# A change to a kernel

A Trainium2 kernel in raw Bass. Each change is traced through the code before it is run; then its result is given, and at the end why.

## The inputs

From the reference program:

~~~python
kernel_name = 'mk_lm_tower_d1_tok_ids2048_r4_d1a29d'
~~~

The reference program's inputs, by name, type and shape:

~~~text
x: int32 [8, 512]
L0_tok_emb_table: float32 [50257, 128]
L0_tok_conv_w: float32 [128, 128, 3]
L0_tok_conv_b: float32 [128]
L0_tok_spos0: float32 [128, 128]
L0_tok_spos1: float32 [128, 128]
L0_attn_w_qkv: float32 [1536, 512]
L0_attn_w_proj: float32 [512, 512]
L0_ffn_gate_w: float32 [512, 8]
L0_ffn_w1: float32 [8, 512, 256]
L0_ffn_b1: float32 [8, 256]
L0_ffn_w2: float32 [8, 256, 512]
L0_ffn_b2: float32 [8, 512]
L0_ffn_shared_w1: float32 [512, 512]
L0_ffn_shared_b1: float32 [512]
L0_ffn_shared_w2: float32 [512, 512]
L0_ffn_shared_b2: float32 [512]
~~~

## The kernel

This version passes the check below. Parts that the changes do not touch are left out, as marked.

~~~python
from contextlib import ExitStack
import numpy as np
import concourse.bass as bass
from concourse import mybir
P = 128
ALU = mybir.AluOpType
ACT = mybir.ActivationFunctionType
AX = mybir.AxisListType.X
F32 = mybir.dt.float32
F16 = mybir.dt.float16
BF16 = mybir.dt.bfloat16
I32 = mybir.dt.int32
B, T = 8, 512
CH = 128
N = 4 * CH
C = T
H, DH = 16, 32
NT, KT = N // P, C // P
G, HG = 4, 4
E_, HID = 8, 256
SH = 512
# ... lines 22 to 32 left out
def build(nc, ids, emb, pe_tab, conv_w, conv_b, spos0, spos1, wqkv, wproj, gate_w, w1, b1, w2, b2,
          sw1, sb1, sw2, sb2, ident_in, mask_in, maskT_in, tri_in, lanes_in, out):
    h1_dram = nc.dram_tensor("h1_rows", [B * N, C], F32, kind="Internal").ap()
    x2_dram = nc.dram_tensor("x2_rows", [B * N, 2 * C], F16, kind="Internal").ap()
# ... lines 37 to 40 left out
def attention_phase(nc, ids, emb, pe_tab, conv_w, conv_b, spos0, spos1, wqkv, wproj,
                    ident_in, mask_in, maskT_in, h1_dram, x2_dram, qk_dram):
    ctx = ExitStack()
    with ctx:
        def sb(name, shape, dt):
            return ctx.enter_context(nc.sbuf_tensor(name, shape, dt))
        def ps(name, shape, dt):
            return ctx.enter_context(nc.psum_tensor(name, shape, dt))
        def sem(name):
            return ctx.enter_context(nc.semaphore(name))
# ... lines 51 to 121 left out
        loaded = sem("loaded")
# ... lines 123 to 129 left out
        def signal(name, per, giver):
            given[giver].append(sem(name))
            return given[giver][-1], per
# ... lines 133 to 192 left out
        def until(eng, signal, b, k):
            s, per = signal
            eng.wait_ge(s, b * per + k + 1)
            if eng in (nc.gpsimd, nc.sync) and not isinstance(b, int):
                eng.sem_inc(passed, 1)
# ... lines 198 to 323 left out
        def _(pool):
# ... lines 325 to 333 left out
            for t in range(B * NT):
                nc.gpsimd.indirect_dma_start(
                    out=emb_all[:, t, :], out_offset=None, in_=emb,
                    in_offset=bass.IndirectOffsetOnAxis(ap=idx[:, t:t + 1], axis=0)).then_inc(gathered, 16)
# ... lines 338 to 340 left out
            def to_integers(rows, asked, given_, b, rs):
                for r in rs:
                    until(pool, asked, b, r + 1)
                    nc.gpsimd.tensor_scalar(rows.xqi[:, r, :], rows.hc[:, r, :], ROUND, None,
                                            ALU.subtract).then_inc(given_[0], 1)
            def parts_of(b, n):
                g, w = n // 2, n % 2
                until(pool, part_step, b, n + 1)
                nc.gpsimd.tensor_tensor(parts[:, g // 2, w, 1, g % 2, :], qk32[:, w, :], parts[:, g // 2, w, 0, g % 2, :],
                                        ALU.subtract).then_inc(parts_ready[0], 1)
# ... lines 351 to 356 left out
            def group_at(b, g, back):
# ... lines 358 to 363 left out
                nc.gpsimd.tensor_tensor(mr2[:, :, :], mr[:, :, :], m, ALU.subtract).then_inc(max_step[0], 1)
# ... lines 365 to 377 left out
            def halves(b, r):
# ... lines 379 to 385 left out
                nc.gpsimd.tensor_tensor(x2p[:, r % 2, 1, :], x2[:, r, :], x2p[:, r % 2, 0, :],
                                        ALU.subtract).then_inc(x2p_ready[0], 1)
# ... lines 388 to 396 left out
        def _(act):
            start_at_one(act, "act")
            act.wait_ge(consts_set, 5)
            act.wait_ge(loaded, 16 * 11)
# ... lines 401 to 408 left out
            def tokens_at(b, hs):
# ... lines 410 to 416 left out
                if hs == 18:
                    full(b, T_CONV)
                    nc.scalar.activation(h[:, 2, PAD:], ps_f[:, :], ACT.Identity,
                                         bias=convb[:, 0:1]).then_inc(h_ready[0], 1)
# ... lines 421 to 425 left out
                if hs in (27, 28):
                    if hs == 27:
                        until(act, fvar_ready, b, 1)
                    for r in range(2 * hs - 54, 2 * hs - 52):
                        nc.scalar.activation(fr.hc[:, r, :], h[:, r, PAD:], ACT.Identity,
                                             bias=fr.negmean[:, r:r + 1]).then_inc(fc_ready[0], 1)
            def q_at(b, hs):
                if hs in (1, 2):
                    if hs == 1:
                        until(act, ff_ready, b, 1)
                    for r in range(2 * hs - 2, 2 * hs):
                        nc.scalar.activation(fr.hc[:, r, :], fr.hc[:, r, :], ACT.Copy, bias=ROUND,
                                             scale=fr.fscale[:, r:r + 1]).then_inc(fq_ready[0], 1)
# ... lines 439 to 450 left out
            def v_at(b, hs, tokens):
                if hs in range(1, 1 + NT):
# ... lines 453 to 458 left out
                    nc.scalar.activation(V[:, i, :], ps_f[:, :], ACT.Copy,
                                         scale=vstep[:, i:i + 1]).then_inc(v_ready[0], 1)
            def maxima_at(b, g, i, q):
                pass
            def group_at(b, g, back):
# ... lines 464 to 466 left out
                nc.scalar.copy(mT[:, :], ps_b[:, :].bitcast(F16)[:, 0:N]).then_inc(mT_ready[0], 1)
            def scores_at(b, k, q, tail=False):
# ... lines 469 to 474 left out
                nc.scalar.activation(pT[:, k % 2, 2 * q:2 * q + 2, 0:w], ps_s2[:, :, 0:w], ACT.Exp,
                                     scale=escale[:, 0:1]).then_inc(p_ready[0], 1)
            def back_at(b, hs, alone):
# ... lines 478 to 481 left out
                if hs in (8, 9):
                    if hs == 8:
                        until(act, bf_ready, b, 1)
                    for r in range(2 * hs - 16, 2 * hs - 14):
                        nc.scalar.activation(bk.hc[:, r, :], bk.hc[:, r, :], ACT.Copy, bias=ROUND,
                                             scale=bk.fscale[:, r:r + 1]).then_inc(bq_ready[0], 1)
# ... lines 488 to 492 left out
        def _(dve):
            start_at_one(dve, "dve")
            nw = [0]
            def wlink(ins):
                nw[0] += 1
                ins.then_inc(w_step, 1)
                dve.wait_ge(w_step, nw[0])
            dve.wait_ge(loaded, 16 * 11)
# ... lines 501 to 504 left out
            for t in range(2):
                nc.vector.tensor_reduce(wsum[:, t:t + 1], wstage[:, :, cols[t]], axis=mybir.AxisListType.XY,
                                        op=ALU.add, apply_absolute_value=True).then_inc(w_summed, 1)
# ... lines 508 to 518 left out
            dve.wait_ge(gathered, 16 * B * NT)
# ... lines 520 to 522 left out
            def less_maximum(b, use, src):
                nc.vector.tensor_reduce(cmax[:, :], src, axis=AX, op=ALU.max).then_inc(tok_step[0], 1)
                until(dve, tok_step, b, 3 * use + 1)
                nc.vector.tensor_tensor(xs[:, :, :], src, cmax[:, :].unsqueeze(2).to_broadcast([P, NT, CH]),
                                        ALU.subtract).then_inc(xs_ready[0], 1)
            def normalised(b, use):
                until(dve, ex_ready, b, use + 1)
                nc.vector.tensor_reduce(csum[:, :], xs[:, :, :], axis=AX, op=ALU.add).then_inc(tok_step[0], 1)
                until(dve, tok_step, b, 3 * use + 2)
                nc.vector.reciprocal(crec[:, :], csum[:, :]).then_inc(tok_step[0], 1)
# ... lines 533 to 538 left out
            def largest(b, rows, asked, rs):
                for r in rs:
                    until(dve, asked, b, r + 1)
                    last = nc.vector.tensor_reduce(rows.amax[:, r:r + 1], rows.hc[:, r, :], axis=AX, op=ALU.max,
                                                   apply_absolute_value=True)
                return last
            def statistic(b, rows, src, r, asked, n, step):
                until(dve, asked, b, n)
                nc.vector.bn_stats(rows.stats[:, r, :], src).then_inc(step[0], 1)
            def aggregate(b, rows, step, n, given_):
# ... lines 549 to 552 left out
                last.then_inc(step[0], 1)
                until(dve, step, b, n + 1)
                nc.vector.tensor_scalar(rows.negmean[:, :], rows.mv[:, :, 0], -1.0, None, ALU.mult)
                nc.vector.tensor_scalar(rows.vare[:, :], rows.mv[:, :, 1], EPS, None, ALU.add).then_inc(given_[0], 1)
            def tokens_at(b, hs):
                if hs == 15:
                    nc.vector.scalar_tensor_tensor(x_tm[:, :, :], emb_all[:, bass.ds(b * NT, NT), :],
                                                   float(np.sqrt(np.float32(CH))), pe_tm[:, :, :],
                                                   ALU.mult, ALU.add).then_inc(x_ready[0], 1)
# ... lines 562 to 581 left out
                if hs == 30:
# ... lines 583 to 588 left out
                    nc.vector.reciprocal(fr.arec[:, :], fr.aval[:, :]).then_inc(fr_step[0], 1)
# ... lines 590 to 624 left out
            def scores_at(b, s, q, tail=False):
                if s % NT == 0 and q == 1 and not (at_start(b) and s == 0):
                    seq, g = (b, s // NT) if s else (b - 1, G)
                    until(dve, pv_done, seq, NT * g)
                    nc.vector.reciprocal(rden[:, :], ps_den[:, :]).then_inc(norm_step[0], 1)
                    until(dve, norm_step, seq, g)
                    nc.vector.tensor_tensor(oT[:, g - 1, :], ps_o[:, :], rden[:, :], ALU.mult).then_inc(o_normed[0], 1)
            def back_at(b, hs, alone):
# ... lines 633 to 636 left out
                if hs == 7:
# ... lines 638 to 641 left out
                    nc.vector.reciprocal(bk.arec[:, :], bk.aval[:, :]).then_inc(bk_step[0], 1)
# ... lines 643 to 646 left out
                if hs in range(14, 14 + NT):
# ... lines 648 to 651 left out
                    nc.vector.scalar_tensor_tensor(h1[:, i, :], ps_b[:, :], bk.astep[:, i:i + 1], h1[:, i, :],
                                                   ALU.mult, ALU.add).then_inc(h1_ready[0], 1)
# ... lines 654 to 658 left out
                if hs in (20, 21):
# ... lines 660 to 663 left out
                    for r in range(2 * hs - 40, 2 * hs - 38):
                        nc.vector.tensor_scalar(x2[:, r, :], h1[:, r, :], bk.mv[:, r, 0:1], bk.rstd[:, r:r + 1],
                                                ALU.subtract, ALU.mult).then_inc(x2_ready[0], 1)
            sequences(dve, maxima_at, scores_at, v_at, q_at, tokens_at, back_at, group_at)
        @block.tensor
        def _(pe):
# ... lines 670 to 811 left out
            def back_at(b, hs, alone):
# ... lines 813 to 830 left out
                else:
                    i = u - B_PROJ
                    for k in range(KT):
                        last = nc.tensor.matmul(ps_b[:, :], bk.xqT[:, k, i * P:(i + 1) * P], wq[:, k, 3 * C:],
                                                start=(k == 0), stop=(k == KT - 1))
                last.then_inc(back_full[0], 1)
            sequences(pe, maxima_at, scores_at, v_at, q_at, tokens_at, back_at, group_at)
def ffn_phase(nc, ident_in, tri_in, lanes_in, gate_w, w1, b1, w2, b2, sw1, sb1, sw2, sb2, h1_dram, x2_dram, out):
    TT = B * N // P
    TILES = 2 * TT + E_
# ... lines 841 to 847 stand in the diff
    y_dram = nc.dram_tensor("expert_rows", [TILES * P, C], F32, kind="Internal").ap()
    ctx = ExitStack()
    with ctx:
        def sb(name, shape, dt):
            return ctx.enter_context(nc.sbuf_tensor(name, shape, dt))
        def sem(name):
            return ctx.enter_context(nc.semaphore(name))
# ... lines 855 to 861 left out
        ew = sb("f_ew", [P, E_, WROW], I32)
        sw1p = sb("f_sw1p", [P, KT, 2, SH], F16)
        sw2p = sb("f_sw2p", [P, FS, 2, C], F16)
        gwp = sb("f_gwp", [P, KT, 2, E_], F16)
        gws = sb("f_gws", [P, KT, E_], F32)
        sb1c = sb("f_sb1c", [P, FS], F32)
        sb2r = sb("f_sb2r", [P, C], F32)
        b2r = sb("f_b2r", [P, E_, C], F32)
        base = sb("f_base", [P, NT, C], F32)
# ... lines 871 to 886 stand in the diff
        act_h = sb("f_act", [P, 2, N], F32)
        gp = sb("f_gp", [P, FS, 2, N], F16)
        L = sb("f_L", [P, TT, E_], F32)
        eqs = sb("f_eqs", [P, TT, E_], F32)
# ... lines 891 to 918 left out
        wcur = big[:, 0:2 * WROW].bitcast(I32).rearrange("p (z w) -> p z w", z=2)
        ga = act_h[:, :, :].rearrange("p a n -> p (a n)").rearrange("p (z f n) -> p z f n", z=D, f=FE)
        gq = gp[:, 0:2, :, :].rearrange("p f a n -> p (f a n)").rearrange("p (z f a n) -> p z f a n", z=D, f=FE, a=2)
        yt = big[:, 4608:4608 + D * C].rearrange("p (z c) -> p z c", z=D)
        yg = ew[:, 0:5, :].rearrange("p e w -> p (e w)").bitcast(F32)[:, 0:D * 2 * C].rearrange(
            "p (z k c) -> p z k c", z=D, k=2)
        bt = h1t
        PS = ctx.enter_context(nc.psum_tensor("f_ps", [P, 8, 512], F32))
        loaded = sem("f_loaded")
        gated = sem("f_gated")
        set_up = sem("f_set_up")
        cast = sem("f_cast")
        passed = sem("f_passed")
        max_ready = sem("f_max_ready")
        all_max = sem("f_all_max")
# ... lines 934 to 939 stand in the diff
        route_dve = sem("f_route_dve")
        route_act = sem("f_route_act")
        given = {"pe": [], "act": [], "dve": [], "pool": [], "sp": []}
        def signal(name, per, giver):
            s = sem(name)
            if giver is None:
                return s, per, 0
            given[giver].append(s)
            return s, per, 1
        x2_loaded = signal("f_x2_loaded", 16, "sp")
        h1_loaded = signal("f_h1_loaded", 16, "sp")
        tr_done = signal("f_tr_done", KT, "pe")
# ... lines 952 to 954 left out
        lg_read = signal("f_lg_read", 1, "dve")
        up_done = signal("f_up_done", FS, "pe")
        gelu_done = signal("f_gelu_done", FS, "act")
        ghi_done = signal("f_ghi_done", FS, "pool")
        glo_done = signal("f_glo_done", FS, "dve")
        down_done = signal("f_down_done", NT, "pe")
# ... lines 961 to 966 stand in the diff
        c_tr = signal("c_tr", 1, "pe")
        c_xT = signal("c_xT", 1, "act")
        c_w1 = signal("c_w1", 1, "dve")
        c_w2 = signal("c_w2", 1, "dve")
        c_up = signal("c_up", 1, "pe")
        c_gelu = signal("c_gelu", 1, "act")
        c_hi = signal("c_hi", 1, "act")
        c_lo = signal("c_lo", 1, "dve")
        c_down = signal("c_down", 1, "pe")
        c_y = signal("c_y", 1, "dve")
# ... lines 977 to 982 left out
        def start_at_one(eng, giver):
            for s in given[giver]:
                eng.sem_inc(s, 1)
        def until(eng, signal, b, k):
            s, per, start = signal
            eng.wait_ge(s, b * per + k + start)
            if eng in (nc.gpsimd, nc.sync) and not isinstance(b, int):
                eng.sem_inc(passed, 1)
        def weights(row):
            w1v = row[:, 0:W1N // 2].bitcast(F16).rearrange("p (k a n) -> p k a n", k=KT, a=2)
            w2v = row[:, W1N // 2:(W1N + W2N) // 2].bitcast(F16).rearrange("p (f a n) -> p f a n", f=FE, a=2)
            b1v = row[:, (W1N + W2N) // 2:WROW].bitcast(F32)
            return w1v, w2v, b1v
        def tile(t, z):
            return t + z // D, z % D
        def in_steps(eng, step):
            for k in (-2, -1, 0):
                step(0, k, True, False)
            with eng.Fori(0, TILES // D - 1) as t:
                for k in range(1, D + 1):
                    step(t, k, False, False)
# ... lines 1004 to 1042 stand in the diff
                    sp.dma_start(y_dram[bass.ds((D * t + z) * P, P), :], yt[:, z, :]).then_inc(c_store[z][0], 16)
            until(sp, base_stored, B, 0)
            with sp.Fori(0, TT // D) as t:
                for z in range(D):
                    until(sp, d_store[z], t, 0)
                    sp.dma_start(bt[:, z, :], base_dram[bass.ds((D * t + z) * P, P), :]).then_inc(d_base[z][0], 16)
                for z in range(D):
                    until(sp, d_done[z], t, 1)
                    sp.dma_start(out[bass.ds((D * t + z) * P, P), :], bt[:, z, :]).then_inc(d_store[z][0], 16)
            for z in range(D):
                until(sp, c_store[z], TILES // D, 0)
                until(sp, d_store[z], TT // D, 0)
        @block.gpsimd
        def _(pool):
            start_at_one(pool, "pool")
            nc.gpsimd.iota(part[:, :], pattern=[[0, 1]], base=0, channel_multiplier=1,
# ... lines 1059 to 1077 stand in the diff
                nc.gpsimd.indirect_dma_start(
                    out=xg[:, z, :], out_offset=None, in_=x2_dram,
                    in_offset=bass.IndirectOffsetOnAxis(ap=now[:, z:z + 1], axis=0)).then_inc(c_gather[z][0], 16)
            pool.wait_ge(set_up, 3)
            pool.wait_ge(routed, 2)
            for z in range(D):
                gather(0, z)
            with pool.Fori(0, TILES // D) as t:
# ... lines 1086 to 1090 left out
            with pool.Fori(0, TT // D) as t:
                for z in range(D):
# ... lines 1093 to 1096 left out
                    for k in range(2):
                        nc.gpsimd.indirect_dma_start(
                            out=yg[:, z, k, :], out_offset=None, in_=y_dram,
                            in_offset=bass.IndirectOffsetOnAxis(ap=now2[:, z, k:k + 1], axis=0)
                        ).then_inc(d_gather[z][0], 16)
            for z in range(D):
                pool.wait_ge(c_gather[z][0], 16 * (TILES // D + 1))
        @block.scalar
# ... lines 1105 to 1132 stand in the diff
                until(act, c_tr, D * t, z + 1)
                nc.scalar.copy(xgT[:, z % 2, :, :, :].rearrange("p k a n -> p (k a n)"),
                               PS[:, z % 2, :].bitcast(F16)).then_inc(c_xT[0], 1)
            def gelus(t, z):
                expert = act.value_load(texp_i[0:1, bass.ds(D * t + z, 1)], min_val=0, max_val=E_ - 1)
# ... lines 1138 to 1148 stand in the diff
                if k >= -1 and (not last or k + 1 < D):
                    gelus(*tile(t, k + 1))
            act.wait_ge(routed, 2)
            in_steps(act, step)
        @block.vector
        def _(dve):
            start_at_one(dve, "dve")
            n = [0]
            def link(ins):
                n[0] += 1
                ins.then_inc(vstep, 1)
                dve.wait_ge(vstep, n[0])
# ... lines 1161 to 1226 stand in the diff
                return ap.unsqueeze(2).to_broadcast([P, TT, E_])
            for e in range(E_):
                nc.vector.memset(prior[:, e:e + 1], float(E_ - e)).then_inc(vstep, 1)
            n[0] += E_
            dve.wait_ge(vstep, n[0])
            pr = prior[:, :].unsqueeze(1).to_broadcast([P, TT, E_])
            for k, src in enumerate((L, L2)):
                link(nc.vector.tensor_reduce(v12[:, k, :], src[:, :, :], axis=AX, op=ALU.max))
                link(nc.vector.tensor_tensor(eqs[:, :, :], src[:, :, :], bc(v12[:, k, :]), ALU.is_equal))
# ... lines 1236 to 1240 left out
            nc.vector.tensor_tensor(dlt[:, :], v12[:, 1, :], v12[:, 0, :], ALU.subtract).then_inc(routed, 1)
            nc.vector.tensor_tensor(both[:, :, :], oh[:, 0, :, :], oh[:, 1, :, :], ALU.add).then_inc(route_dve, 1)
# ... lines 1243 to 1279 left out
            last.then_inc(route_dve, 1)
            link(nc.vector.tensor_tensor(tsel[:, :, 0:E_ - 1], lanes[:, 0:TILES].unsqueeze(2).to_broadcast([P, TILES, E_ - 1]),
                                         tend[:, tc, 0:E_ - 1].unsqueeze(1).to_broadcast([P, TILES, E_ - 1]), ALU.is_ge))
            link(nc.vector.tensor_reduce(texp[:, :], tsel[:, :, 0:E_ - 1], axis=AX, op=ALU.add))
            link(nc.vector.tensor_copy(texp_i[:, :], texp[:, :]))
            dve.wait_ge(route_pe, 2)
            link(nc.vector.tensor_copy(tok_f[:, :], PS[:, 2, 0:TILES]))
            link(nc.vector.scalar_tensor_tensor(tok_f[:, :], PS[:, 2, TILES:2 * TILES], float(P), tok_f[:, :], ALU.mult, ALU.add))
            nc.vector.tensor_copy(tok_i[:, 0:TILES], tok_f[:, :]).then_inc(routed, 1)
            dve.wait_ge(route_act, 1)
            link(nc.vector.tensor_scalar(gate[:, 0, :], exd[:, :], 1.0, None, ALU.add))
            link(nc.vector.reciprocal(gate[:, 0, :], gate[:, 0, :]))
            link(nc.vector.tensor_tensor(gate[:, 1, :], exd[:, :], gate[:, 0, :], ALU.mult))
# ... lines 1293 to 1312 stand in the diff
                if not last or k + 2 < D:
                    load_w(*tile(t, k + 2), 0, None if k < 0 else c_up, *tile(t, k))
                if k >= 0 and (not last or k < D):
                    low(*tile(t, k))
                if k >= 1:
                    rows(*tile(t, k - 1))
                if k >= -1 and (not last or k + 1 < D):
                    load_w(*tile(t, k + 1), 1, None if k < 1 else c_down, *tile(t, k - 1))
            in_steps(dve, step)
            with dve.Fori(0, TT // D) as t:
                for z in range(D):
                    until(dve, d_gather[z], t, 32)
                    until(dve, d_base[z], t, 16)
                    nc.vector.scalar_tensor_tensor(bt[:, z, :], yg[:, z, 0, :], gate[:, 0, bass.ds(D * t + z, 1)],
                                                   bt[:, z, :], ALU.mult, ALU.add).then_inc(d_acc[0], 1)
                    until(dve, d_acc, D * t, z + 1)
                    nc.vector.scalar_tensor_tensor(bt[:, z, :], yg[:, z, 1, :], gate[:, 1, bass.ds(D * t + z, 1)],
                                                   bt[:, z, :], ALU.mult, ALU.add).then_inc(d_done[z][0], 1)
        @block.tensor
        def _(pe):
            start_at_one(pe, "pe")
            PAIRS = ((0, 0), (0, 1), (1, 0))
# ... lines 1335 to 1341 stand in the diff
                        for a in range(2):
# ... lines 1343 to 1351 stand in the diff
                        for xa, wa in PAIRS:
                            last = nc.tensor.matmul(PS[:, 5, i * E_:(i + 1) * E_], xT[:, k, xa, i * P:(i + 1) * P],
                                                    gwp[:, k, wa, :], start=(m == 0), stop=(m == 3 * KT - 1))
                            m += 1
                last.then_inc(lg_done[0], 1)
                for f in range(FS):
                    if f == 1:
                        until(pe, lg_read, b, 1)
                    if f >= 2:
                        until(pe, gelu_done, b, f - 1)
                    m = 0
                    for k in range(KT):
                        for xa, wa in PAIRS:
                            last = nc.tensor.matmul(PS[:, 4 + f % 2, :], sw1p[:, k, wa, f * P:(f + 1) * P], xT[:, k, xa, :],
# ... lines 1366 to 1376 stand in the diff
                        for ga_, wa in PAIRS:
                            last = nc.tensor.matmul(PS[:, 6 + i % 2, :], gp[:, f, ga_, i * P:(i + 1) * P], sw2p[:, f, wa, :],
# ... lines 1379 to 1384 stand in the diff
            nc.tensor.matmul(PS[:, 1, 0:TT * E_], ones[:, :], te, start=True, stop=True).then_inc(route_pe, 1)
            pe.wait_ge(route_dve, 3)
            for m in range(2 * TT):
                last = nc.tensor.matmul(PS[:, 2, 0:2 * TILES], lo_hot[:, m, :], hi_hot[:, m, :, :].rearrange("p a m -> p (a m)"),
# ... lines 1389 to 1391 left out
            def turn(t, z):
                until(pe, c_gather[z], t, 16)
                for k in range(KT):
                    for a in range(2):
                        q = (2 * k + a) * P
                        last = nc.tensor.transpose(PS[:, z % 2, :].bitcast(F16)[:, q:q + P],
                                                   xg[:, z, a * C + k * P:a * C + (k + 1) * P], ident[:, :])
                last.then_inc(c_tr[0], 1)
# ... lines 1400 to 1424 left out
            def step(t, k, first, last):
                if not last or k + 2 < D:
                    turn(*tile(t, k + 2))
                if k >= -1 and (not last or k + 1 < D):
                    up(*tile(t, k + 1), k < 1)
                if k >= 1:
                    down(*tile(t, k - 1))
# ... lines 1432 to 1478 left out
~~~

## The check

Each version is built for the chip and then run in the instruction-level simulator with its race detector on. The run must end, and the outputs must be finite and agree with the reference within bounds. A version can fail by a data race, a semaphore race, a deadlock, NaN or inf, wrong values, a read of memory that it has not written, or a refusal by the build. The simulator fills memory that was never written with NaN and refuses most reads of bytes that still belong to an earlier tile. The race detector takes semaphore waits and drains, with what follows from them, as order. Queue order serves between TensorE's matmuls and transposes, except in the row-tile case below; on another engine it does not order a compute instruction's write after an earlier compute instruction's read, whatever the distance. It also counts as data races, when nothing orders them, two engines on one PSUM bank and 32-partition quadrant, reads included; two matmuls from different row tiles of one tiling mode into one bank and quadrant; and two Pool instructions in which different Q7 cores both read or both write the same 16 partitions, the cores being counted from each operand's start partition. A wait on an engine's compute instruction covers its earlier compute instructions. Most reads of SBUF or PSUM bytes last written under another tensor's name are refused, padding included.

## Change 1, to the kernel above

~~~diff
--- before.py
+++ after.py
@@ -841,7 +841,10 @@
     FS = SH // P
     FE = HID // P
     W1N, W2N = KT * 2 * HID, FE * 2 * C
-    WROW = (W1N + W2N) // 2 + FE
+    WB1 = (W1N + W2N) // 2
+    WDOWN, WHUP, WYDN = WB1 + FE, WB1 + FE + 1, WB1 + FE + 2
+    WROW = WB1 + FE + 3
+    assert B == E_
     D = 4
     TOP = 2.0 ** 10
     base_dram = nc.dram_tensor("base_rows", [B * N, C], F32, kind="Internal").ap()
@@ -871,16 +874,24 @@
         big = sb("f_big", [P, 8704], F32)
         lo_hot = big[:, 0:4096].bitcast(BF16).rearrange("p (n m) -> p n m", m=P)
         hi_hot = big[:, 4096:8704].bitcast(BF16).rearrange("p (n a m) -> p n a m", a=2, m=TILES)
-        wmax = sb("f_wmax", [P, 8], F32)
-        wall = sb("f_wall", [P, 8], F32)
-        wpow = sb("f_wpow", [P, 8], F32)
-        wup = sb("f_wup", [P, 8], F32)
-        wdown = sb("f_wdown", [P, 8], F32)
-        hb = sb("f_hb", [P, 2], F32)
-        hpow = sb("f_hpow", [P, 2], F32)
-        hup = sb("f_hup", [P, 2], F32)
-        hdn = sb("f_hdn", [P, 2], F32)
-        ydn = sb("f_ydn", [P, 2], F32)
+        wmax = sb("f_wmax", [P, 4], F32)
+        wall = sb("f_wall", [P, 4], F32)
+        wpow = sb("f_wpow", [P, 4], F32)
+        wup = sb("f_wup", [P, 4], F32)
+        wdown = sb("f_wdown", [P, 4], F32)
+        hb = sb("f_hb", [P, 1], F32)
+        hpow = sb("f_hpow", [P, 1], F32)
+        hup = sb("f_hup", [P, 1], F32)
+        hdn = sb("f_hdn", [P, 1], F32)
+        ydn = sb("f_ydn", [P, 1], F32)
+        emax = sb("f_emax", [P, 3], F32)
+        eall = sb("f_eall", [P, 3], F32)
+        epow = sb("f_epow", [P, 3], F32)
+        eup = sb("f_eup", [P, 3], F32)
+        edown = sb("f_edown", [P, 3], F32)
+        ehb = sb("f_ehb", [P, 1], F32)
+        ehup = sb("f_ehup", [P, 1], F32)
+        ehdn = sb("f_ehdn", [P, 1], F32)
         x2t = sb("f_x2t", [P, NT, 2 * C], F16)
         h1t = sb("f_h1t", [P, NT, C], F32)
         xT = sb("f_xT", [P, KT, 2, N], F16)
@@ -934,6 +945,7 @@
         vstep = sem("f_vstep")
         scaled = sem("f_scaled")
         high_ready = sem("f_high_ready")
+        b1_loaded = sem("f_b1_loaded")
         stage_free = sem("f_stage_free")
         routed = sem("f_routed")
         route_pe = sem("f_route_pe")
@@ -961,6 +973,13 @@
         h1b_done = signal("f_h1b_done", NT, "pool")
         base_done = signal("f_base_done", NT, "dve")
         base_stored = signal("f_base_stored", 16, "sp")
+        e_loaded = signal("e_loaded", 32, "sp")
+        e_max = signal("e_max", 1, "dve")
+        e_all = signal("e_all", 1, "pool")
+        e_step = signal("e_step", 8, "dve")
+        e_scaled = signal("e_scaled", 1, "dve")
+        e_high = signal("e_high", 2, "act")
+        e_low = signal("e_low", 1, "dve")
         c_now = signal("c_now", 1, "pool")
         d_now = signal("d_now", 1, "pool")
         c_gather = [signal("c_gather%d" % z, 16, None) for z in range(D)]
@@ -1004,39 +1023,50 @@
             for k in range(1, D + 1):
                 step(TILES // D - 1, k, False, True)
         block = ctx.enter_context(nc.Block())
-        stage = {0: big[:, 0:8192].rearrange("p (e k n) -> p e k n", e=E_, k=KT),
-                 1: big[:, 0:8192].rearrange("p (e f n) -> p e f n", e=E_, f=FE),
-                 2: big[:, 0:KT * SH].rearrange("p (k n) -> p k n", k=KT),
-                 3: big[:, KT * SH:KT * SH + FS * C].rearrange("p (f n) -> p f n", f=FS),
-                 4: gws[:, :, :]}
+        stage_sw1 = big[:, 0:KT * SH].rearrange("p (k n) -> p k n", k=KT)
+        stage_sw2 = big[:, KT * SH:KT * SH + FS * C].rearrange("p (f n) -> p f n", f=FS)
+        e0 = KT * SH + FS * C
+        stage_e = (big[:, e0:e0 + KT * HID].rearrange("p (k n) -> p k n", k=KT),
+                   big[:, e0 + KT * HID:e0 + KT * HID + FE * C].rearrange("p (f n) -> p f n", f=FE))
+        def in_turns(eng, turn):
+            turn(0, True, False)
+            with eng.Fori(1, B - 1) as b:
+                turn(b, False, False)
+            turn(B - 1, False, True)
         @block.sync
         def _(sp):
             start_at_one(sp, "sp")
             for dst, src in ((identf[:, :], ident_in), (trif[:, :], tri_in), (lanes[:, :], lanes_in),
                              (gws[:, :, :], gate_w.rearrange("(k p) e -> p k e", p=P)),
-                             (sb1c[:, :], sb1), (ew[:, :, WROW - FE:].bitcast(F32), b1),
+                             (sb1c[:, :], sb1),
+                             (stage_sw1, sw1.rearrange("(k p) n -> p k n", p=P)),
+                             (stage_sw2, sw2.rearrange("(f p) n -> p f n", p=P))):
+                sp.dma_start(dst, src).then_inc(loaded, 16)
+            def load_x2(b):
+                sp.dma_start(x2t[:, :, :],
+                             x2_dram[bass.ds(b * N, N), :].rearrange("(i p) c -> p i c", p=P)).then_inc(x2_loaded[0], 16)
+            load_x2(0)
+            for dst, src in ((ew[:, :, WB1:WB1 + FE].bitcast(F32), b1),
                              (sb2r[:, :], sb2.rearrange("(a n) -> a n", a=1).to_broadcast([P, C])),
                              (b2r[:, :, :].rearrange("p e n -> p (e n)"),
                               b2.rearrange("(a e) n -> a (e n)", a=1).to_broadcast([P, E_ * C]))):
-                sp.dma_start(dst, src).then_inc(loaded, 16)
-            for e in range(E_):
-                sp.dma_start(stage[0][:, e, :, :], w1[e, :, :].rearrange("(k p) n -> p k n", p=P)).then_inc(gated, 16)
-            sp.wait_ge(stage_free, 1)
-            for e in range(E_):
-                sp.dma_start(stage[1][:, e, :, :], w2[e, :, :].rearrange("(f p) n -> p f n", p=P)).then_inc(gated, 16)
-            sp.wait_ge(stage_free, 2)
-            sp.dma_start(stage[2], sw1.rearrange("(k p) n -> p k n", p=P)).then_inc(gated, 16)
-            sp.dma_start(stage[3], sw2.rearrange("(f p) n -> p f n", p=P)).then_inc(gated, 16)
-            with sp.Fori(0, B) as b:
-                until(sp, tr_done, b, 0)
-                sp.dma_start(x2t[:, :, :],
-                             x2_dram[bass.ds(b * N, N), :].rearrange("(i p) c -> p i c", p=P)).then_inc(x2_loaded[0], 16)
-                until(sp, base_done, b, 0)
+                sp.dma_start(dst, src).then_inc(b1_loaded, 16)
+            def turn(b, first, last):
+                if not first:
+                    until(sp, base_done, b - 1, NT)
                 sp.dma_start(h1t[:, :, :],
                              h1_dram[bass.ds(b * N, N), :].rearrange("(i p) c -> p i c", p=P)).then_inc(h1_loaded[0], 16)
+                if not first:
+                    until(sp, e_low, b - 1, 1)
+                sp.dma_start(stage_e[0], w1[bass.ds(b, 1), :, :].rearrange("o (k p) n -> p (o k) n", p=P)).then_inc(e_loaded[0], 16)
+                sp.dma_start(stage_e[1], w2[bass.ds(b, 1), :, :].rearrange("o (f p) n -> p (o f) n", p=P)).then_inc(e_loaded[0], 16)
+                if not last:
+                    until(sp, tr_done, b, KT)
+                    load_x2(b + 1)
                 until(sp, base_done, b, NT)
                 sp.dma_start(base_dram[bass.ds(b * N, N), :].rearrange("(i p) c -> p i c", p=P),
                              base[:, :, :]).then_inc(base_stored[0], 16)
+            in_turns(sp, turn)
             with sp.Fori(0, TILES // D) as t:
                 for z in range(D):
                     until(sp, c_y, D * t, z + 1)
@@ -1059,19 +1089,22 @@
                            allow_small_or_imprecise_dtypes=True).then_inc(set_up, 1)
             nc.gpsimd.memset(ones[:, :], 1.0).then_inc(set_up, 1)
             nc.gpsimd.memset(tok_i[:, TILES:], 0).then_inc(set_up, 1)
-            for k, (c0, c1) in enumerate(((0, 1), (1, 2), (2, 7))):
-                pool.wait_ge(max_ready, k + 1)
-                nc.gpsimd.partition_all_reduce(wall[:, c0:c1], wmax[:, c0:c1], P,
-                                               bass.bass_isa.ReduceOp.max).then_inc(all_max, 1)
-            pool.wait_ge(loaded, 16 * 8)
+            pool.wait_ge(max_ready, 1)
+            nc.gpsimd.partition_all_reduce(wall[:, :], wmax[:, :], P, bass.bass_isa.ReduceOp.max).then_inc(all_max, 1)
+            pool.wait_ge(b1_loaded, 16 * 3)
             pool.wait_ge(route_dve, 1)
-            with pool.Fori(0, B) as b:
+            def turn(b, first, last):
                 until(pool, h1_loaded, b, 16)
                 for f in range(FS):
                     nc.gpsimd.tensor_tensor(h1t[:, f, :], h1t[:, f, :], sb2r[:, :], ALU.add).then_inc(h1b_done[0], 1)
                     until(pool, gelu_done, b, f + 1)
-                    nc.gpsimd.tensor_scalar(gp[:, f, 0, :], act_h[:, f % 2, :], hup[:, 1:2], None,
+                    nc.gpsimd.tensor_scalar(gp[:, f, 0, :], act_h[:, f % 2, :], hup[:, 0:1], None,
                                             ALU.mult).then_inc(ghi_done[0], 1)
+                    if f == 1:
+                        until(pool, e_max, b, 1)
+                        nc.gpsimd.partition_all_reduce(eall[:, :], emax[:, :], P,
+                                                       bass.bass_isa.ReduceOp.max).then_inc(e_all[0], 1)
+            in_turns(pool, turn)
             def gather(t, z):
                 nc.gpsimd.tensor_copy(now[:, z:z + 1], tok_i[:, bass.ds(D * t + z, 1)]).then_inc(c_now[0], 1)
                 until(pool, c_now, D * t, z + 1)
@@ -1105,28 +1138,31 @@
         def _(act):
             start_at_one(act, "act")
             act.wait_ge(scaled, 1)
-            for e in range(E_):
-                nc.scalar.activation(weights(ew[:, e, :])[0][:, :, 0, :], stage[0][:, e, :, :], ACT.Copy,
-                                     scale=wup[:, 0:1]).then_inc(high_ready, 1)
-            act.wait_ge(scaled, 2)
-            for e in range(E_):
-                nc.scalar.activation(weights(ew[:, e, :])[1][:, :, 0, :], stage[1][:, e, :, :], ACT.Copy,
-                                     scale=wup[:, 1:2]).then_inc(high_ready, 1)
-            act.wait_ge(scaled, 3)
-            for dst, src, col in ((sw1p[:, :, 0, :], stage[2], 2), (sw2p[:, :, 0, :], stage[3], 3), (gwp[:, :, 0, :], stage[4], 4)):
+            for dst, src, col in ((gwp[:, :, 0, :], gws[:, :, :], 2), (sw1p[:, :, 0, :], stage_sw1, 0),
+                                  (sw2p[:, :, 0, :], stage_sw2, 1)):
                 nc.scalar.activation(dst, src, ACT.Copy, scale=wup[:, col:col + 1]).then_inc(high_ready, 1)
-            act.wait_ge(loaded, 16 * 8)
-            with act.Fori(0, B) as b:
+            def columns(b):
                 for k in (0, 2):
                     until(act, tr_done, b, k + 1)
                     nc.scalar.copy(xT[:, k, :, :].rearrange("p a n -> p (a n)"),
                                    PS[:, k, :].bitcast(F16)).then_inc(xT_even[0], 1)
+            def turn(b, first, last):
+                if first:
+                    columns(0)
                 for f in range(FS):
                     until(act, up_done, b, f + 1)
-                    if f >= 2:
+                    if f >= 2 or not first:
                         until(act, glo_done, b, f - 1)
                     nc.scalar.activation(act_h[:, f % 2, :], PS[:, 4 + f % 2, :], ACT.Gelu, bias=sb1c[:, f:f + 1],
-                                         scale=wdown[:, 2:3]).then_inc(gelu_done[0], 1)
+                                         scale=wdown[:, 0:1]).then_inc(gelu_done[0], 1)
+                if not last:
+                    columns(b + 1)
+                until(act, e_scaled, b, 1)
+                row = ew[:, bass.ds(b, 1), :].rearrange("p o w -> p (o w)")
+                for k in range(2):
+                    nc.scalar.activation(weights(row)[k][:, :, 0, :], stage_e[k], ACT.Copy,
+                                         scale=eup[:, k:k + 1]).then_inc(e_high[0], 1)
+            in_turns(act, turn)
             act.wait_ge(routed, 1)
             nc.scalar.activation(exd[:, :], dlt[:, :], ACT.Exp).then_inc(route_act, 1)
             def rows_out(t, z):
@@ -1138,11 +1174,12 @@
                 until(act, c_up, D * t, z + 1)
                 for f in range(FE):
                     last = nc.scalar.activation(ga[:, z, f, :], PS[:, 2 + z % 2, f * P:(f + 1) * P], ACT.Gelu,
-                                                bias=ew[:, bass.ds(expert, 1), WROW - FE + f].bitcast(F32),
-                                                scale=wdown[:, 0:1])
+                                                bias=ew[:, bass.ds(expert, 1), WB1 + f].bitcast(F32),
+                                                scale=ew[:, bass.ds(expert, 1), WDOWN].bitcast(F32))
                 last.then_inc(c_gelu[0], 1)
                 until(act, c_gelu, D * t, z + 1)
-                nc.scalar.activation(gq[:, z, :, 0, :], ga[:, z, :, :], ACT.Copy, scale=hup[:, 0:1]).then_inc(c_hi[0], 1)
+                nc.scalar.activation(gq[:, z, :, 0, :], ga[:, z, :, :], ACT.Copy,
+                                     scale=ew[:, bass.ds(expert, 1), WHUP].bitcast(F32)).then_inc(c_hi[0], 1)
             def step(t, k, first, last):
                 if not last or k + 2 < D:
                     rows_out(*tile(t, k + 2))
@@ -1161,66 +1198,90 @@
             def powers(src, pw):
                 link(nc.vector.tensor_scalar(pw, src, 2.0 ** -100, None, ALU.max))
                 link(nc.vector.tensor_scalar(pw.bitcast(I32), pw.bitcast(I32), 0x7F800000, None, ALU.bitwise_and))
-            def scales(k, c0, c1):
-                dve.wait_ge(all_max, k)
-                powers(wall[:, c0:c1], wpow[:, c0:c1])
-                link(nc.vector.reciprocal(wup[:, c0:c1], wpow[:, c0:c1]))
-                link(nc.vector.tensor_scalar(wup[:, c0:c1], wup[:, c0:c1], TOP, None, ALU.mult))
-                nc.vector.tensor_scalar(wdown[:, c0:c1], wpow[:, c0:c1], 1.0 / TOP, None, ALU.mult).then_inc(scaled, 1)
-            def largest(src, col, axis=mybir.AxisListType.XY):
-                return nc.vector.tensor_reduce(wmax[:, col:col + 1], src, axis=axis, op=ALU.max, apply_absolute_value=True)
-            dve.wait_ge(loaded, 16 * 8)
+            def largest(dst, src, axis=mybir.AxisListType.XY):
+                return nc.vector.tensor_reduce(dst, src, axis=axis, op=ALU.max, apply_absolute_value=True)
+            dve.wait_ge(loaded, 16 * 7)
             nc.vector.tensor_copy(ident[:, :], identf[:, :])
             nc.vector.tensor_copy(tri[:, :], trif[:, :]).then_inc(cast, 1)
-            for k in range(2):
-                dve.wait_ge(gated, 16 * E_ * (k + 1))
-                largest(big[:, 0:8192], k, AX).then_inc(max_ready, 1)
-                scales(k + 1, k, k + 1)
-                for e in range(E_):
-                    dve.wait_ge(high_ready, k * E_ + e + 1)
-                    w = weights(ew[:, e, :])[k]
-                    last = nc.vector.scalar_tensor_tensor(w[:, :, 1, :], stage[k][:, e, :, :], wup[:, k:k + 1],
-                                                          w[:, :, 0, :], ALU.mult, ALU.subtract)
-                last.then_inc(stage_free, 1)
-            dve.wait_ge(gated, 16 * (2 * E_ + 2))
-            largest(stage[2], 2)
-            largest(stage[3], 3)
-            largest(stage[4], 4)
-            largest(ew[:, :, WROW - FE:WROW].bitcast(F32), 5)
-            largest(sb1c[:, :], 6, AX).then_inc(max_ready, 1)
-            scales(3, 2, 7)
-            for col, (dst, src) in ((2, (sw1p, stage[2])), (3, (sw2p, stage[3])), (4, (gwp, stage[4]))):
-                dve.wait_ge(high_ready, 2 * E_ + col - 1)
-                last = nc.vector.scalar_tensor_tensor(dst[:, :, 1, :], src, wup[:, col:col + 1], dst[:, :, 0, :],
-                                                      ALU.mult, ALU.subtract)
-            last.then_inc(stage_free, 1)
-            link(nc.vector.scalar_tensor_tensor(hb[:, 0:1], wall[:, 0:1], float(C), wall[:, 5:6], ALU.mult, ALU.add))
-            link(nc.vector.scalar_tensor_tensor(hb[:, 1:2], wall[:, 2:3], float(C), wall[:, 6:7], ALU.mult, ALU.add))
+            for col, src in enumerate((stage_sw1, stage_sw2, gws[:, :, :])):
+                largest(wmax[:, col:col + 1], src)
+            largest(wmax[:, 3:4], sb1c[:, :], AX).then_inc(max_ready, 1)
+            dve.wait_ge(all_max, 1)
+            powers(wall[:, :], wpow[:, :])
+            link(nc.vector.reciprocal(wup[:, :], wpow[:, :]))
+            link(nc.vector.tensor_scalar(wup[:, :], wup[:, :], TOP, None, ALU.mult))
+            nc.vector.tensor_scalar(wdown[:, :], wpow[:, :], 1.0 / TOP, None, ALU.mult).then_inc(scaled, 1)
+            for n_, (dst, src, col) in enumerate(((gwp, gws[:, :, :], 2), (sw1p, stage_sw1, 0), (sw2p, stage_sw2, 1))):
+                dve.wait_ge(high_ready, n_ + 1)
+                nc.vector.scalar_tensor_tensor(dst[:, :, 1, :], src, wup[:, col:col + 1], dst[:, :, 0, :],
+                                               ALU.mult, ALU.subtract).then_inc(stage_free, 1)
+            dve.wait_ge(scaled, 1)
+            link(nc.vector.scalar_tensor_tensor(hb[:, :], wall[:, 0:1], float(C), wall[:, 3:4], ALU.mult, ALU.add))
             powers(hb[:, :], hpow[:, :])
             link(nc.vector.reciprocal(hup[:, :], hpow[:, :]))
             link(nc.vector.tensor_scalar(hup[:, :], hup[:, :], 2.0 ** 14, None, ALU.mult))
             link(nc.vector.tensor_scalar(hdn[:, :], hpow[:, :], 2.0 ** -14, None, ALU.mult))
-            link(nc.vector.tensor_tensor(ydn[:, 0:1], hdn[:, 0:1], wdown[:, 1:2], ALU.mult))
-            nc.vector.tensor_tensor(ydn[:, 1:2], hdn[:, 1:2], wdown[:, 3:4], ALU.mult).then_inc(route_dve, 1)
+            nc.vector.tensor_tensor(ydn[:, :], hdn[:, :], wdown[:, 1:2], ALU.mult).then_inc(route_dve, 1)
             dve.wait_ge(route_dve, 1)
-            with dve.Fori(0, B) as b:
+            dve.wait_ge(b1_loaded, 16 * 3)
+            def columns(b):
                 for k in (1, 3):
                     until(dve, tr_done, b, k + 1)
                     nc.vector.tensor_copy(xT[:, k, :, :].rearrange("p a n -> p (a n)"),
                                           PS[:, k, :].bitcast(F16)).then_inc(xT_odd[0], 1)
+            def expert_scales(b, row):
+                n = [0]
+                def step(ins):
+                    n[0] += 1
+                    ins.then_inc(e_step[0], 1)
+                    until(dve, e_step, b, n[0])
+                f = row.bitcast(F32)
+                until(dve, e_all, b, 1)
+                step(nc.vector.tensor_scalar(epow[:, :], eall[:, :], 2.0 ** -100, None, ALU.max))
+                nc.vector.scalar_tensor_tensor(ehb[:, :], eall[:, 0:1], float(C), eall[:, 2:3], ALU.mult, ALU.add)
+                step(nc.vector.tensor_scalar(epow[:, :].bitcast(I32), epow[:, :].bitcast(I32), 0x7F800000, None, ALU.bitwise_and))
+                nc.vector.tensor_scalar(edown[:, :], epow[:, :], 1.0 / TOP, None, ALU.mult)
+                nc.vector.reciprocal(eup[:, :], epow[:, :])
+                step(nc.vector.tensor_scalar(ehb[:, :], ehb[:, :], 2.0 ** -100, None, ALU.max))
+                nc.vector.tensor_scalar(f[:, WDOWN:WDOWN + 1], epow[:, 0:1], 1.0 / TOP, None, ALU.mult)
+                step(nc.vector.tensor_scalar(eup[:, :], eup[:, :], TOP, None, ALU.mult))
+                step(nc.vector.tensor_scalar(ehb[:, :].bitcast(I32), ehb[:, :].bitcast(I32), 0x7F800000, None, ALU.bitwise_and))
+                nc.vector.tensor_scalar(ehdn[:, :], ehb[:, :], 2.0 ** -14, None, ALU.mult)
+                step(nc.vector.reciprocal(ehup[:, :], ehb[:, :]))
+                nc.vector.tensor_scalar(f[:, WHUP:WHUP + 1], ehup[:, :], 2.0 ** 14, None, ALU.mult)
+                nc.vector.tensor_tensor(f[:, WYDN:WYDN + 1], ehdn[:, :], edown[:, 1:2], ALU.mult).then_inc(e_scaled[0], 1)
+            def turn(b, first, last):
+                row = ew[:, bass.ds(b, 1), :].rearrange("p o w -> p (o w)")
+                if first:
+                    columns(0)
                 until(dve, lg_done, b, 1)
                 nc.vector.tensor_scalar(L[:, bass.ds(b * NT, NT), :], PS[:, 5, 0:NT * E_].rearrange("p (i e) -> p i e", e=E_),
-                                        wdown[:, 4:5], None, ALU.mult).then_inc(lg_read[0], 1)
+                                        wdown[:, 2:3], None, ALU.mult).then_inc(lg_read[0], 1)
+                until(dve, e_loaded, b, 32)
+                for k in range(2):
+                    largest(emax[:, k:k + 1], stage_e[k])
+                largest(emax[:, 2:3], row[:, WB1:WB1 + FE].bitcast(F32), AX).then_inc(e_max[0], 1)
                 for f in range(FS):
                     until(dve, ghi_done, b, f + 1)
-                    nc.vector.scalar_tensor_tensor(gp[:, f, 1, :], act_h[:, f % 2, :], hup[:, 1:2], gp[:, f, 0, :],
+                    nc.vector.scalar_tensor_tensor(gp[:, f, 1, :], act_h[:, f % 2, :], hup[:, 0:1], gp[:, f, 0, :],
                                                    ALU.mult, ALU.subtract).then_inc(glo_done[0], 1)
-                until(dve, base_stored, b, 0)
+                if not last:
+                    columns(b + 1)
+                expert_scales(b, row)
+                if not first:
+                    until(dve, base_stored, b, 0)
                 for i in range(NT):
                     until(dve, down_done, b, i + 1)
                     until(dve, h1b_done, b, i + 1)
-                    nc.vector.scalar_tensor_tensor(base[:, i, :], PS[:, 6 + i % 2, :], ydn[:, 1:2], h1t[:, i, :],
+                    nc.vector.scalar_tensor_tensor(base[:, i, :], PS[:, 6 + i % 2, :], ydn[:, 0:1], h1t[:, i, :],
                                                    ALU.mult, ALU.add).then_inc(base_done[0], 1)
+                until(dve, e_high, b, 2)
+                for k in range(2):
+                    w = weights(row)[k]
+                    ins = nc.vector.scalar_tensor_tensor(w[:, :, 1, :], stage_e[k], eup[:, k:k + 1], w[:, :, 0, :],
+                                                         ALU.mult, ALU.subtract)
+                ins.then_inc(e_low[0], 1)
+            in_turns(dve, turn)
             until(dve, lg_read, B, 0)
             dve.wait_ge(set_up, 3)
             def bc(ap):
@@ -1293,20 +1354,22 @@
             dve.wait_ge(routed, 2)
             def load_w(t, z, which, used, tu, zu):
                 expert = dve.value_load(texp_i[0:1, bass.ds(D * t + z, 1)], min_val=0, max_val=E_ - 1)
-                a, c = ((0, W1N // 2), (W1N // 2, (W1N + W2N) // 2))[which]
+                a, c = ((0, W1N // 2), (W1N // 2, WROW))[which]
                 if used is not None:
                     until(dve, used, D * tu, zu + 1)
                 nc.vector.tensor_copy(wcur[:, z % 2, a:c], ew[:, bass.ds(expert, 1), a:c].rearrange("p o w -> p (o w)")
                                       ).then_inc((c_w1, c_w2)[which][0], 1)
             def low(t, z):
                 until(dve, c_hi, D * t, z + 1)
-                nc.vector.scalar_tensor_tensor(gq[:, z, :, 1, :], ga[:, z, :, :], hup[:, 0:1], gq[:, z, :, 0, :],
+                nc.vector.scalar_tensor_tensor(gq[:, z, :, 1, :], ga[:, z, :, :],
+                                               wcur[:, z % 2, WHUP:WHUP + 1].bitcast(F32), gq[:, z, :, 0, :],
                                                ALU.mult, ALU.subtract).then_inc(c_lo[0], 1)
             def rows(t, z):
                 expert = dve.value_load(texp_i[0:1, bass.ds(D * t + z, 1)], min_val=0, max_val=E_ - 1)
                 until(dve, c_down, D * t, z + 1)
                 until(dve, c_store[z], t, 0)
-                nc.vector.scalar_tensor_tensor(yt[:, z, :], PS[:, 4 + z % 2, :], ydn[:, 0:1],
+                nc.vector.scalar_tensor_tensor(yt[:, z, :], PS[:, 4 + z % 2, :],
+                                               wcur[:, z % 2, WYDN:WYDN + 1].bitcast(F32),
                                                b2r[:, bass.ds(expert, 1), :].rearrange("p o n -> p (o n)"),
                                                ALU.mult, ALU.add).then_inc(c_y[0], 1)
             def step(t, k, first, last):
@@ -1335,7 +1398,7 @@
             pe.wait_ge(set_up, 3)
             pe.wait_ge(cast, 1)
             pe.wait_ge(stage_free, 3)
-            with pe.Fori(0, B) as b:
+            def columns(b):
                 until(pe, x2_loaded, b, 16)
                 for k in range(KT):
                     for i in range(NT):
@@ -1343,9 +1406,13 @@
                             last = nc.tensor.transpose(PS[:, k, :].bitcast(F16)[:, a * N + i * P:a * N + (i + 1) * P],
                                                        x2t[:, i, a * C + k * P:a * C + (k + 1) * P], ident[:, :])
                     last.then_inc(tr_done[0], 1)
+            def turn(b, first, last_turn):
+                if first:
+                    columns(0)
                 until(pe, xT_even, b, 2)
                 until(pe, xT_odd, b, 2)
-                until(pe, gelu_done, b, 0)
+                if not first:
+                    until(pe, gelu_done, b, 0)
                 for i in range(NT):
                     m = 0
                     for k in range(KT):
@@ -1366,11 +1433,11 @@
                                                     start=(m == 0), stop=(m == 3 * KT - 1))
                             m += 1
                     last.then_inc(up_done[0], 1)
+                if not last_turn:
+                    columns(b + 1)
                 until(pe, glo_done, b, FS)
                 for i in range(NT):
-                    if i < 2:
-                        until(pe, base_done, b, 0)
-                    else:
+                    if i >= 2 or not first:
                         until(pe, base_done, b, i - 1)
                     m = 0
                     for f in range(FS):
@@ -1379,6 +1446,7 @@
                                                     start=(m == 0), stop=(m == 3 * FS - 1))
                             m += 1
                     last.then_inc(down_done[0], 1)
+            in_turns(pe, turn)
             pe.wait_ge(route_dve, 2)
             te = both[:, :, :].rearrange("p t e -> p (t e)")
             nc.tensor.matmul(PS[:, 0, 0:TT * E_], tri[:, :], te, start=True, stop=True)
~~~

### Trace

1. Inventory, in diff order.
 - Constants: WROW grows from 2050 to 2053 words, with WB1=2048, WDOWN=2050, WHUP=2051, WYDN=2052.
 - Tiles: the small scale tiles shrink, and emax, eall, epow, eup, edown, ehb, ehup and ehdn appear.
 - Semaphores: b1_loaded, and the signals e_loaded (32), e_max, e_all, e_step (8), e_scaled, e_high (2), e_low.
 - SP: the staged weight loads become stage_sw1, stage_sw2 and a per-turn stage_e; `Fori(0, B)` becomes in_turns.
 - Pool: one all-reduce at the start, one per turn into eall.
 - Act: per-turn high halves; Gelu and Copy scales are read from ew at WDOWN and WHUP.
 - DVE: expert_scales and per-turn low halves. In the expert phase, load_w part 1 now ends at WROW, low reads wcur WHUP, and rows reads wcur WYDN.
 - PE: columns(b+1) moves between the up and down matmuls, on banks 0-3.

2. Layout. KT*SH+FS*C = 4096, and stage_e takes 1024+1024 words, so it ends at 6144 of 8704. wcur takes 2*2053 = 4106 words and yt begins at 4608, so they do not meet. yg needs 4096 of 5*2053 words. The growth in space is some hundred bytes, and the total cannot be formed from the printed lines.

3. Start, DVE. Seven DMAs give loaded = 112, and DVE waits for 16*7. The largest calls write wmax, Pool waits max_ready 1, and all_max 1 comes back. The high halves arrive in the order gwp, sw1p, sw2p, and the DVE loop waits high_ready 1, 2, 3 in that same order. stage_free reaches 3, as PE asks. b1_loaded reaches 48, and both Pool and DVE wait for 48. The order holds.

4. Can the turns deadlock? Turn 0: SP loads h1 and stage_e, then waits tr_done 4+1. PE gives that in columns(0), since x2_loaded reaches 17. Next x2(1) loads. DVE passes lg_done and e_loaded 33, then gives e_max before its ghi loop. Pool at f == 1 waits for that e_max and returns e_all. After the ups PE runs columns(1), for which x2(1) is already loading. Act copies even columns and DVE odd ones. expert_scales gives e_scaled, Act gives e_high, and DVE ends with e_low. SP in turn 1 waits base_done(0, NT), then e_low(0). Both depend only on turn 0. Turn 7 calls no columns(8) and no load_x2(8). No cycle appears.

5. PSUM and xT. Does columns(b+1) overwrite banks 0-3 while they are read? `until(pe, xT_even, b, 2)` and the odd counterpart precede it. Are xT rewrites safe from the up matmuls? tr_done(b+1) is later on PE than up(b), and the Trainium skill's TensorE page says matmuls complete in program order. Bank 4 and 5 reuse waits on gelu_done(b, 0) and lg_read.

6. act_h and gp across turns. For f=0 in turn 1, glo_done(1, -1) means value 4, which is f=2 of turn 0 finished, the last reader of slot 0. gp in turn b+1 follows up_done(b+1), which PE issues after down(b). Both are closed.

7. stage_e and the e tiles. The refill waits e_low(b-1), which came after e_high 2, so the Act reads are covered too. emax is rewritten only after DVE passed e_all. eup is rewritten after e_high. In expert_scales each dependent group has a step between: there are six, and e_step has room for 8. Is the period right? n runs only to 6, while the period is 8, so the count must be 8 per turn. Counting the printed step calls: epow max, epow and, ehb max, eup times TOP, ehb and, ehup reciprocal.

8. Correction to step 7: six increments against a period of 8 would make turn 1 wait for 8+1+1 = 10. No other line increments e_step: the edown, eup reciprocal, WDOWN, ehdn, WHUP and ehb add instructions are bare, and the last one gives e_scaled. The hunk prints the whole of expert_scales and of DVE's turn.
 - Turn 0: start_at_one leaves e_step at 1. The waits are 0*8+n+1 = 2 to 7, and the six increments meet them. e_step ends at 7.
 - Turn 1: `step` raises it to 8, then `until(dve, e_step, b, n[0])` asks 1*8+1+1 = 10.
 - The next increment stands behind this wait on the same engine. e_step stays at 8.

9. Who else could raise it? The signal is in given["dve"] and start_at_one adds 1 once. The only printed `e_step[0]` is in step. Other engines then follow: Act waits e_scaled(1), SP waits base_done(1, NT), and PE's down matmuls stop at base_done. The engines stop for ever in turn 1.

10. Is there a race before that point? In turn 0, the ehb add is covered by the second step's wait before ehb is maxed. The eup reciprocal is covered by the third step's wait before eup is scaled. ehdn and edown are covered by the sixth before WYDN is formed. The wup and wdown writes precede `dve.wait_ge(scaled, 1)` and the hb work. Nothing open is found.

11. Expert phase, though not reached. In step k, rows(k-1) reads `wcur[:, z % 2, WYDN:WYDN + 1]`. Then load_w(k+1, 1) rewrites the same slot, now including words 2048 to 2052. Its only wait is c_down(k-1), a PE count that rows had already passed, so it says nothing about rows having read. At k=1 this is rows(0) against load_w(2, 1), both in slot 0. Queue order on DVE does not cover a write after a read, so this is a data race. Likewise low(k) reads WHUP written by load_w(k, 1), and c_hi(k) descends from c_w1(k), not from that copy. The Trainium skill's VectorE page warns that a same-engine read after a write needs a semaphore.

12. Operands. The scale pointers at WDOWN and WHUP are [P, 1] fp32 in SBUF. The size-1 `o` axis merged with k changes no address. Neither gives a fault on the printed lines.

13. Weighing. Two faults stand: the e_step count of 6 against a period of 8, which stops DVE in turn 1 on every schedule, and the wcur race in the later expert phase. The stop is met first, before any expert tile is computed. The forecast is a hang.

Verdict before the run: it deadlocks (chance of passing: 2 in 100).

### Result

The version deadlocked.

~~~text
DeadlockException: Deadlock detected!
simulate(): machine quiescent with 42 timeline(s) still parked — deadlock:
  core 0 I-6243: parked on SemWait { wait: SyncWait { sync_type: semaphore, id: 194, ant_name: Some("f_base_done"), wait_mode: sem_ge_reg, wait_value: None, wait_reg: Some("SP_tmp_6231") }, receive_overhead_ns: 0 }
  core 0 I-6426: parked on SemWait { wait: SyncWait { sync_type: semaphore, id: 182, ant_name: Some("f_h1_loaded"), wait_mode: sem_ge_reg, wait_value: None, wait_reg: Some("Pool_tmp_6423") }, receive_overhead_ns: 8 }
  core 0 I-7344: parked on SemWait { wait: SyncWait { sync_type: semaphore, id: 199, ant_name: Some("e_step"), wait_mode: sem_ge_reg, wait_value: None, wait_reg: Some("DVE_tmp_7341") }, receive_overhead_ns: 7 }
  core 0 I-8623: parked on SemWait { wait: SyncWait { sync_type: semaphore, id: 194, ant_name: Some("f_base_done"), wait_mode: sem_ge_reg, wait_value: None, wait_reg: Some("PE_tmp_8524") }, receive_overhead_ns: 29 }
[cut]
~~~

## Trying a fix

Step 8 found it: DVE's park on `e_step` (I-7344) is six increments per turn against period 8. `f_base_done` (SP, PE) and `f_h1_loaded` (Pool) only follow. A repair needs period 6, and waits on `c_y` and `c_w2` for step 11's `wcur` hazards.

~~~diff
--- before.py
+++ after.py
@@ -977,5 +977,5 @@
         e_max = signal("e_max", 1, "dve")
         e_all = signal("e_all", 1, "pool")
-        e_step = signal("e_step", 8, "dve")
+        e_step = signal("e_step", 6, "dve")
         e_scaled = signal("e_scaled", 1, "dve")
         e_high = signal("e_high", 2, "act")
@@ -1362,4 +1362,5 @@
             def low(t, z):
                 until(dve, c_hi, D * t, z + 1)
+                until(dve, c_w2, D * t, z + 1)
                 nc.vector.scalar_tensor_tensor(gq[:, z, :, 1, :], ga[:, z, :, :],
                                                wcur[:, z % 2, WHUP:WHUP + 1].bitcast(F32), gq[:, z, :, 0, :],
@@ -1381,5 +1382,5 @@
                     rows(*tile(t, k - 1))
                 if k >= -1 and (not last or k + 1 < D):
-                    load_w(*tile(t, k + 1), 1, None if k < 1 else c_down, *tile(t, k - 1))
+                    load_w(*tile(t, k + 1), 1, None if k < 1 else c_y, *tile(t, k - 1))
             in_steps(dve, step)
             with dve.Fori(0, TT // D) as t:
~~~

Turn b now starts with e_step at 6b+1 and asks 6b+2 to 6b+7, which its increments reach. `rows` runs before the `load_w` that waits for its c_y, and that instruction already follows c_down. Part 1 of tile k is issued a step before `low(k)`, so c_w2 is reachable. No space is added. The risk is a fault in left-out lines, such as a reuse of `big` or `ew`, that the stop hid; it looks small. Chance of passing: 86 in 100.

The patched version passed the check.

The pass confirms that period 6 lets all turns finish, on every wait the simulator met; on a chip the patched version was not run. The patch cures the stop and keeps the whole change. The `c_w2` and `c_y` waits were not tested alone, so the run does not prove that either is needed. No other printed place needs mending.

## Why change 1 failed

The rule comes from the code's own `until`, which waits for `b * per + k + start`: the period has to equal the increments given in one turn. Before the change these chains stood outside the loops over `b` and went through `link`, which counts each increment it gives and has no period. For `wcur`, the rule is that DVE queue order does not cover a write after a read, nor a read after a write. Before the change `low` and `rows` read the fixed tiles `hup` and `ydn`, and `c_down` was enough because nothing on DVE read the slot. A chip would hang too (not run): the count is in the program, and the Trainium skill's page on debugging hangs names unsatisfiable semaphore waits as a cause.

The trace in hindsight. The forecast was right. Step 8 decided it, by counting six calls and comparing 10 with 8. Step 7 was false in "e_step has room for 8" and "so the count must be 8 per turn", which step 8 corrected. Step 4's "No cycle appears" left out `e_step`, whose wait is never met. The result confirms step 9's stops for SP and PE; Act's is not in the printed part. Step 9's "The engines stop for ever in turn 1" is too wide: Pool has all it needs to finish turn 1, and by the code its wait on `f_h1_loaded` is that of turn 2. Step 11's races on `wcur` were not run, since turn 1 stops first. The patched version orders both places: `until(dve, c_w2, D * t, z + 1)` stands before the WHUP read, and `c_y` replaces `c_down` before the slot is rewritten. In step 11, that `c_hi(k)` descends from `c_w1(k)` and not from the part 1 copy likely holds, but it rests on left-out PE lines.

To carry over. When a change adds a semaphore whose wait is turn times a period plus a count, count the increments printed in one turn and compare them with the period; then compute the first wait of turn 1, because turn 0 passes with too large a period.
